# A change to a kernel

A Trainium2 kernel in raw Bass. Each change is traced through the code before it is run; then its result is given, and at the end why.

## The inputs

From the reference program:

~~~python
kernel_name = 'mk_adaln_attn_ffn_d1_seqx_r8_84e520'
~~~

The reference program's inputs, by name, type and shape:

~~~text
x: float32 [32, 32, 512]
itok_B_78_3631: int32 [32]
itok_Bx16_0_63: int32 [32, 16]
itok_B_207_1644: int32 [32]
L0_cond_log_dt: float32 [32]
L0_cond_C: float32 [32, 64, 2]
L0_cond_log_A_real: float32 [32, 64]
L0_cond_A_imag: float32 [32, 64]
L0_cond_D: float32 [32]
L0_attn_w_qkv: float32 [6144, 512]
L0_attn_w_dense: float32 [512, 4096]
L0_cond2_Wq: float32 [4096, 512]
L0_cond2_Wk: float32 [1024, 512]
L0_cond2_Wv: float32 [1024, 512]
L0_cond2_Wo: float32 [512, 4096]
L0_cond2_q_norm_w: float32 [128]
L0_cond2_k_norm_w: float32 [128]
L0_cond2_k_cache: float32 [64, 32, 8, 128]
L0_cond2_v_cache: float32 [64, 32, 8, 128]
L0_ffn_lora_A: float32 [8, 16, 512]
L0_ffn_lora_B: float32 [8, 512, 16]
L0_ffn_W: float32 [512, 512]
L0_ffn_bias: float32 [512]
L0_ffn_lora_weights: float32 [8]
~~~

## The kernel

This version passes the check below. Parts that the changes do not touch are left out, as marked.

~~~python
from contextlib import ExitStack
import numpy as np
import concourse.bass as bass
from concourse import mybir
F32 = mybir.dt.float32
F32R = mybir.dt.float32r
I32 = mybir.dt.int32
ALU = mybir.AluOpType
ACT = mybir.ActivationFunctionType
X = mybir.AxisListType.X
P = 128
B, S, E = 32, 32, 512
# ... lines 13 to 16 left out
HQ, HK, D = 32, 8, 128
G = HQ // HK
N_MODES = 64
PAGES, PSIZE, NPP = 64, 32, 16
CACHE = NPP * PSIZE
KEYS = CACHE + S
# ... lines 23 to 53 left out
C_PART = C_KEYPOS + KEYS
# ... lines 55 to 83 left out
def reduce_angle(step, v, ang, k, row_shift):
    step(v.scalar_tensor_tensor(out=k, in0=ang, scalar=1.0 / TWO_PI, in1=row_shift, op0=ALU.mult, op1=ALU.add))
    step(v.tensor_scalar(k, k, ROUND, ROUND, ALU.add, ALU.subtract))
    for part in PI2:
        step(v.scalar_tensor_tensor(out=ang, in0=k, scalar=-part, in1=ang, op0=ALU.mult, op1=ALU.add))
    step(v.scalar_tensor_tensor(out=ang, in0=row_shift, scalar=TWO_PI, in1=ang, op0=ALU.mult, op1=ALU.add))
    step(v.tensor_scalar(ang, ang, float(np.float32(3.1415925)), float(np.float32(-3.1415925)), ALU.min, ALU.max))
def accurate_exp(step, v, x, r, k, ki):
    step(v.tensor_scalar(x, x, -87.0, 88.0, ALU.max, ALU.min))
    step(v.tensor_scalar(k, x, 1.0 / float(np.log(2.0)), ROUND, ALU.mult, ALU.add))
    step(v.tensor_scalar(k, k, ROUND, None, ALU.subtract))
# ... lines 95 to 102 left out
class Weights:
    def __init__(self, ctx, nc):
        self.raw = ctx.enter_context(nc.sbuf_tensor("w_raw", [P, 2, EC, 5 * D], F32))
        self.hi = ctx.enter_context(nc.sbuf_tensor("w_hi", [P, 2, EC, 5 * D], F32R))
        self.lo = ctx.enter_context(nc.sbuf_tensor("w_lo", [P, 2, EC, 5 * D], F32R))
# ... lines 108 to 112 left out
def ssm_conv(nc, io, cst, x_res, y_hi, y_lo, weights, space):
    with ExitStack() as ctx:
# ... lines 115 to 182 left out
        def _(sp):
# ... lines 184 to 193 left out
            for n in range(2):
                at = (HQ + HK) * D + n * E
                sp.dma_start(weights.raw[:, n, :, 0:E], w_qkv[:, :, at:at + E]).then_inc(v_weights_in, 16)
# ... lines 197 to 212 left out
        def _(pool):
# ... lines 214 to 229 left out
            tt(n_im, t0, t1, ALU.subtract).then_inc(ratio_ready, 1)
# ... lines 231 to 235 left out
        def _(act):
# ... lines 237 to 244 left out
            def take_kernel(g):
                act.wait_ge(kern_done, g + 1)
                nc.scalar.activation(group(kern, g).rearrange("i h j -> i (h j)"), p_kern[:, g, 0:HG * J_STEPS],
                                     ACT.Copy).then_inc(kern_taken, 1)
# ... lines 249 to 253 left out
            for q in range(S // 4):
                act.wait_ge(y_ready, q + 1)
                nc.scalar.activation(four_heads(y_hi[:, :, :], q), four_heads(y_flat, q), ACT.Copy).then_inc(hi_ready, 1)
                if q < EC:
                    for n, c in v_pieces(q):
                        nc.scalar.activation(weights.hi[:, n, c, 0:E], weights.raw[:, n, c, 0:E], ACT.Copy).then_inc(v_weights_hi, 1)
        @block.vector
        def _(v):
# ... lines 262 to 300 left out
            step(v.tensor_tensor(ct_re, t0, t1, ALU.subtract))
# ... lines 302 to 325 left out
            def split_low(q):
                v.wait_ge(hi_ready, q + 1)
                v.tensor_tensor(four_heads(y_lo[:, :, :], q), four_heads(y_flat, q), four_heads(y_hi[:, :, :], q).bitcast(F32),
                                ALU.subtract).then_inc(split_done, 1)
# ... lines 330 to 341 left out
            for q in range(1, S // 4):
                mask_outputs(q)
                split_low(q - 1)
                if q <= EC:
                    for n, c in v_pieces(q - 1):
                        v.wait_ge(v_weights_hi, n * EC + c + 1)
                        v.tensor_tensor(weights.lo[:, n, c, 0:E], weights.raw[:, n, c, 0:E],
                                        weights.hi[:, n, c, 0:E].bitcast(F32), ALU.subtract).then_inc(v_weights_lo, 1)
# ... lines 350 to 376 left out
def three_pass(pe, out, a_hi, a_lo, b_hi, b_lo, start, stop):
    pe.matmul(out, a_hi, b_hi, start=start, stop=False)
    pe.matmul(out, a_hi, b_lo, start=False, stop=False)
    return pe.matmul(out, a_lo, b_hi, start=False, stop=stop)
def gqa(nc, io, cst, x_res, y_hi, y_lo, weights, tables):
    with ExitStack() as ctx:
        sb = lambda name, shape, dt=F32: ctx.enter_context(nc.sbuf_tensor(name, shape, dt))
        sem = lambda name: ctx.enter_context(nc.semaphore(name))
        w_raw, w_hi, w_lo = weights.raw[:, 0], weights.hi[:, 0], weights.lo[:, 0]
        wd_raw, wd_hi, wd_lo = (a[:, 1, :, 0:E] for a in (weights.raw, weights.hi, weights.lo))
        q_t = sb("q_t", [P, B, G, S])
        k_t = sb("k_t", [P, TOK])
        o_hi = sb("o_hi", [P, G, TOK], F32R)
        o_lo = sb("o_lo", [P, G, TOK], F32R)
# ... lines 391 to 397 left out
        p_score = ctx.enter_context(nc.psum_tensor("p_score", [P, 2, 4, P], F32))
# ... lines 399 to 413 left out
        scores_done = sem("scores_done")
        masked = sem("masked")
# ... lines 416 to 430 left out
        QT = 2 * (G + 1)
# ... lines 432 to 438 left out
        second = lambda k: isinstance(k, int) and k == 1
# ... lines 440 to 442 left out
        def _(sp):
            sp.dma_start(w_raw[:, :, 0:E], w_qkv[:, :, 0:E]).then_inc(w_in, 16)
            sp.dma_start(w_raw[:, :, E:5 * D], w_qkv[:, :, HQ * D:HQ * D + D]).then_inc(w_in, 16)
            sp.dma_start(wd_raw[:, :, :], w_dense[:, 0:G, :]).then_inc(wd_in, 16)
# ... lines 447 to 451 left out
            def body(k, first, last):
                q_col, k_col, v_col = sp.snap(k * (G * D) + G * D), sp.snap(k * D + (HQ + 1) * D), sp.snap(k * D)
                d_row = sp.snap(k * G + G)
# ... lines 455 to 457 left out
                if last:
                    sp.wait_ge(w_lo_ready, EC * HK)
                    sp.dma_start(weights.raw[:, 0, :, 0:E], w_next[:, :, 0:E]).then_inc(w_next_in, 16)
                    sp.wait_ge(wd_lo_ready, G * HK)
                    sp.dma_start(weights.raw[:, 1, :, 0:E], w_next[:, :, E:2 * E]).then_inc(w_next_in, 16)
                else:
# ... lines 464 to 466 left out
                    sp.wait_ge(wd_lo_ready, G * (k + 1))
                    sp.dma_start(wd_raw[:, :, :], w_dense[:, bass.ds(d_row, G), :]).then_inc(wd_in, 16)
# ... lines 469 to 472 left out
        def _(act):
            def split_w(k):
                act.wait_ge(w_in, 32 * k + 32)
                act.wait_ge(proj_done, TT if isinstance(k, int) and k == 0 else k * QT + VT)
                nc.scalar.activation(w_hi[:, :, :], w_raw[:, :, :], ACT.Copy).then_inc(w_hi_ready, 1)
            def split_next():
                act.wait_ge(w_next_in, 16)
                act.wait_ge(proj_done, VT + HK * QT)
                nc.scalar.activation(w_hi[:, :, 0:E], w_raw[:, :, 0:E], ACT.Copy).then_inc(w_hi_ready, 1)
            for t in range(VT):
# ... lines 483 to 487 left out
                nc.scalar.activation(v_out[:, t % 2, :], p_proj[:, t % 2, :], ACT.Copy).then_inc(proj_taken, 1)
# ... lines 489 to 491 left out
            def split_values(k, hf):
                act.wait_ge(val_done, 2 * k + hf + 1)
                for j in range(4):
                    nc.scalar.activation(pick(o_hi, hf, j), p_val[:, j, :, :].rearrange("p bg (g s) -> p bg g s", s=S),
                                         ACT.Copy).then_inc(o_hi_ready, 1)
            def split_wd(k):
                act.wait_ge(wd_in, 16 * k + 16)
                if isinstance(k, int) and k == 0:
# ... lines 500 to 502 left out
                for c in range(G):
                    nc.scalar.activation(wd_hi[:, c, :], wd_raw[:, c, :], ACT.Copy).then_inc(wd_hi_ready, 1)
            def body(k, first, last):
                for i in range(QT):
                    act.wait_ge(proj_done, k * QT + VT + i + 1)
                    hf, head = i // (G + 1), i % (G + 1)
                    if head < G:
# ... lines 510 to 512 left out
                    nc.scalar.activation(to, p_proj[:, i % 2, :].rearrange("p (b s) -> p b s", s=S), ACT.Copy).then_inc(proj_taken, 1)
# ... lines 514 to 534 left out
            for i in range(OT):
                act.wait_ge(out_added, (HK - 1) * OT + i + 3)
                at = slice(i // EC * HALF, (i // EC + 1) * HALF)
                nc.scalar.activation(y_hi[:, i % EC, at], x_res[:, i % EC, at], ACT.Copy).then_inc(x_hi_ready, 1)
        @block.vector
        def _(v):
            flat = lambda a: a.rearrange("p a b -> p (a b)")
            def centre(k, hf):
                n = 2 * k + hf + 1
                v.wait_ge(scores_done, n)
                v.transpose(out=flat(probs[:, hf, :, :]), in_=flat(p_score[:, hf, :, :])).then_inc(unfolded, 1)
                v.wait_ge(unfolded, n)
                v.scalar_tensor_tensor(out=probs[:, hf, :, :], in0=probs[:, hf, :, :], scalar=SCALE,
                                       in1=bc(causal, 1, [P, B // 2, S]), op0=ALU.mult, op1=ALU.add).then_inc(masked, 1)
                v.wait_ge(masked, n)
                v.tensor_reduce(top[:, hf, :], probs[:, hf, :, :], X, ALU.max).then_inc(top_ready, 1)
                v.wait_ge(top_ready, n)
                v.tensor_tensor(probs[:, hf, :, :], probs[:, hf, :, :], bc(top[:, hf, :], 2, [P, B // 2, S]),
                                ALU.subtract).then_inc(centred, 1)
            def normalise(k, hf, first):
                n = 2 * k + hf + 1
                v.wait_ge(exp_done, n)
                v.tensor_reduce(total[:, hf, :], probs[:, hf, :, :], X, ALU.add).then_inc(total_ready, 1)
                v.wait_ge(total_ready, n)
                v.reciprocal(total[:, hf, :], total[:, hf, :]).then_inc(inverse_ready, 1)
                v.wait_ge(inverse_ready, n)
                v.tensor_tensor(probs[:, hf, :, :], probs[:, hf, :, :], bc(total[:, hf, :], 2, [P, B // 2, S]),
                                ALU.mult).then_inc(probs_ready, 1)
                v.wait_ge(probs_ready, n)
                if not first:
                    v.wait_ge(val_done, n - 2)
                v.transpose(out=flat(probs_t[:, hf, :, :]), in_=flat(probs[:, hf, :, :])).then_inc(turned, 1)
# ... lines 567 to 570 left out
            def split_values(k, hf):
                for j in range(4):
                    v.wait_ge(o_hi_ready, 8 * k + 4 * hf + j + 1)
                    v.tensor_tensor(pick(o_lo, hf, j), p_val[:, j, :, :].rearrange("p bg (g s) -> p bg g s", s=S),
                                    pick(o_hi, hf, j).bitcast(F32), ALU.subtract).then_inc(o_lo_ready, 1)
            def split_w(k, c):
                cols = slice(0, 5 * D if not isinstance(k, int) or k < HK else E)
                if c == 0:
                    v.wait_ge(w_hi_ready, k + 1)
                v.tensor_tensor(w_lo[:, c, cols], w_raw[:, c, cols], w_hi[:, c, cols].bitcast(F32), ALU.subtract).then_inc(w_lo_ready, 1)
            def split_wd(k):
                for c in range(G):
                    v.wait_ge(wd_hi_ready, G * k + c + 1)
                    v.tensor_tensor(wd_lo[:, c, :], wd_raw[:, c, :], wd_hi[:, c, :].bitcast(F32), ALU.subtract).then_inc(wd_lo_ready, 1)
            def body(k, first, last):
                if first:
                    centre(k, 0)
                    normalise(k, 0, first)
# ... lines 589 to 592 left out
                    normalise(k, 1, first)
# ... lines 594 to 598 left out
                normalise(k, 0, first)
# ... lines 600 to 604 left out
                normalise(k, 1, first)
# ... lines 606 to 621 left out
            def split_x(i):
                v.wait_ge(x_hi_ready, i + 1)
                at = slice(i // EC * HALF, (i // EC + 1) * HALF)
                v.tensor_tensor(y_lo[:, i % EC, at], x_res[:, i % EC, at], y_hi[:, i % EC, at].bitcast(F32), ALU.subtract).then_inc(x_lo_ready, 1)
# ... lines 626 to 631 left out
        def _(pe):
            for t in range(VT):
                if t >= 2:
                    pe.wait_ge(proj_taken, t - 1)
                for c in range(EC):
                    at = slice(t % TT * P, (t % TT + 1) * P)
                    last_mm = three_pass(pe, p_proj[:, t % 2, :], y_hi[:, c, at], y_lo[:, c, at],
                                         weights.hi[:, t // TT, c, 0:E], weights.lo[:, t // TT, c, 0:E],
                                         c == 0, c == EC - 1)
                last_mm.then_inc(proj_done, 1)
            def product_tile(k, i, between=lambda: None, final=False):
# ... lines 643 to 651 left out
                for g in range(G):
                    if i == 0:
                        pe.wait_ge(wd_lo_ready, G * k + g + 1)
                    last_mm = three_pass(pe, p_proj[:, i % 2, :], wd_hi[:, g, to], wd_lo[:, g, to],
                                         o_hi[:, g, at], o_lo[:, g, at], g == 0, g == G - 1)
                last_mm.then_inc(out_done, 1)
            def scores(k, hf, first):
                if not first:
                    pe.wait_ge(unfolded, 2 * k + hf - 1)
                for bg in range(4):
                    for j in range(4):
                        b = hf * B // 2 + 4 * bg + j
                        mm = pe.matmul(p_score[j * S:(j + 1) * S, hf, bg, :], k_t[:, b * S:(b + 1) * S],
                                       q_t[:, b, :, :].rearrange("p g s -> p (g s)"), start=True, stop=True)
                mm.then_inc(scores_done, 1)
            def values(k, hf, first):
                if hf == 0:
                    pe.wait_ge(v_in, 16 * k + 16)
                pe.wait_ge(turned, 2 * k + hf + 1)
                if not (first and hf == 0):
                    pe.wait_ge(o_lo_ready, 8 * k + 4 * hf)
                for n in range(B // 2):
                    bg, j = n // 4, n % 4
                    rows = slice(S * j, S * j + S)
                    mm = pe.matmul(p_val[:, j, bg, :], v_nat[rows, hf * 4 + bg, :], probs_t[rows, hf, bg, :],
                                   start=True, stop=True)
                mm.then_inc(val_done, 1)
            def body(k, first, last):
                for i in range(QT):
                    hf, head = i // (G + 1), i % (G + 1)
                    if second(k) and i == 4:
                        values(0, 1, False)
# ... lines 684 to 686 left out
                    if i == G + 2:
                        scores(k, 0, first)
                    at = slice(hf * HALF, (hf + 1) * HALF)
                    m = slice(head * D, (head + 1) * D)
                    for c in range(EC):
                        if i == 0:
                            pe.wait_ge(w_lo_ready, EC * k + c + 1)
                        last_mm = three_pass(pe, p_proj[:, i % 2, :], w_hi[:, c, m], w_lo[:, c, m],
                                             y_hi[:, c, at], y_lo[:, c, at], c == 0, c == EC - 1)
                    last_mm.then_inc(proj_done, 1)
                if first:
                    pe.wait_ge(proj_taken, k * QT + VT + QT)
                    scores(k, 1, first)
                    values(k, 0, first)
                    return
                for i in range(OT):
                    product_tile(k - 1, i, (lambda: scores(k, 1, first)) if i == 1 else (lambda: None))
                    if i % EC == EC - 1:
                        values(k, i // EC, first)
# ... lines 706 to 708 left out
def _loop(eng, start, end, body):
    with eng.Fori(start, end) as i:
# ... lines 711 to 713 left out
class PageTables:
# ... lines 715 to 738 left out
    def load_keys(self, sp, numbers, which, keys, done, k_pages):
        for j in which:
            sp.dma_start(keys[:, j, :, :].rearrange("p h s -> p (h s)"),
                         k_pages[bass.ds(numbers[j], 1), :, :].rearrange("o d n -> (o d) n")).then_inc(done, 16)
# ... lines 743 to 750 left out
    def load_new(self, sp, b, queries, keys, done, qk):
        mine = qk[bass.ds(b, 1), :, :].rearrange("o d n -> (o d) n")
        sp.dma_start(queries, mine[:, HK * S:(HK + HQ) * S]).then_inc(done, 16)
        sp.dma_start(keys[:, NPP, :, :].rearrange("p h s -> p (h s)"), mine[:, 0:HK * S]).then_inc(done, 16)
# ... lines 755 to 765 left out
def cached_qkv(nc, io, cst, x_res, x_hi, x_lo, weights, tables):
    with ExitStack() as ctx:
        sb = lambda name, shape, dt=F32: ctx.enter_context(nc.sbuf_tensor(name, shape, dt))
        sem = lambda name: ctx.enter_context(nc.semaphore(name))
        w_raw, w_hi, w_lo = (a[:, :, :, 0:E] for a in (weights.raw, weights.hi, weights.lo))
# ... lines 771 to 815 left out
        def _(sp):
            def load_w(n, slot, col):
                if not (isinstance(n, int) and n == 2):
# ... lines 819 to 850 left out
        def _(act):
            for t in range(PAIR):
# ... lines 853 to 858 left out
                nc.scalar.activation(v_out[:, t % 2, :], p_tile[:, t % 4, :], ACT.Copy).then_inc(tile_taken, 1)
            def split_hi(n, slot, c):
                if c == 0:
                    act.wait_ge(w_in[slot], 8 * (n - slot))
                    act.wait_ge(tile_done, (n - 1) * TT)
                nc.scalar.activation(w_hi[:, slot, c, :], w_raw[:, slot, c, :], ACT.Copy).then_inc(hi_piece, 1)
            def put(m, i):
                u = (m - 1) * PAIR + i
                act.wait_ge(turned, u + 1)
                if not (isinstance(u, int) and u < 4):
# ... lines 869 to 871 left out
                nc.scalar.activation(stage[:, i % 4, :, :, :].rearrange("p b h s -> p h b s"),
                                     p_turn[:, i % 2, :, :].rearrange("p h (b s) -> p h b s", s=S), ACT.Copy).then_inc(staged, 1)
            def body(m, first, last):
                for i in range(PAIR):
# ... lines 876 to 886 left out
                    if 1 <= i % TT <= EC and not (last and i >= TT):
                        split_hi(2 * m + 1 + i // TT, (1 + i // TT) % 2, i % TT - 1)
# ... lines 889 to 892 left out
        def _(pool):
            def split_lo(n, slot, c):
                pool.wait_ge(hi_piece, (n - 1) * EC + c + 1)
                nc.gpsimd.tensor_tensor(w_lo[:, slot, c, :], w_raw[:, slot, c, :], w_hi[:, slot, c, :].bitcast(F32),
                                        ALU.subtract).then_inc(lo_piece, 1)
            for n in range(1, 3):
                for c in range(EC):
                    split_lo(n, n % 2, c)
# ... lines 901 to 904 left out
            def tiles(m, first, last):
                for i in range(PAIR):
# ... lines 907 to 910 left out
                    if 1 <= i % TT <= EC and not (last and i >= TT):
                        split_lo(2 * m + 1 + i // TT, (1 + i // TT) % 2, i % TT - 1)
# ... lines 913 to 920 left out
        def _(v):
            step = Chain(v, step_s)
            def split_hi(n, slot, c):
                if c == 0 and n == 2:
                    v.wait_ge(w_in[slot], 16)
                    v.wait_ge(tile_done, TT)
                v.tensor_copy(w_hi[:, slot, c, :], w_raw[:, slot, c, :]).then_inc(hi_piece, 1)
            for c in range(EC):
                split_hi(1, 1, c)
# ... lines 930 to 951 left out
            def scale_and_rotate(m, i, key):
# ... lines 953 to 957 left out
                if not (isinstance(u, int) and u < 4):
# ... lines 959 to 970 left out
            for c in range(EC):
                split_hi(2, 0, c)
# ... lines 973 to 975 left out
        def _(pe):
            def project(m, i):
                t = m * PAIR + i
                if i % TT == 0 and not (isinstance(t, int) and t == 0):
                    pe.wait_ge(lo_piece, (2 * m + i // TT) * EC)
                if not (isinstance(t, int) and t < 4):
                    pe.wait_ge(tile_taken, t - 3)
                rows = slice(i % TT * P, (i % TT + 1) * P)
                for c in range(EC):
                    mm = three_pass(pe, p_tile[:, i % 4, :], x_hi[:, c, rows], x_lo[:, c, rows],
                                    w_hi[:, i // TT, c, :], w_lo[:, i // TT, c, :], c == 0, c == EC - 1)
                mm.then_inc(tile_done, 1)
            def turn(m, i):
                u = (m - 1) * PAIR + i
                pe.wait_ge(rotated, u + 1)
                if not (isinstance(u, int) and u < 2):
# ... lines 992 to 1008 left out
class OutputWeights:
    def __init__(self, ctx, nc):
        self.raw = ctx.enter_context(nc.sbuf_tensor("wo_raw", [P, 2, G, E], F32))
        self.hi = ctx.enter_context(nc.sbuf_tensor("wo_hi", [P, 2, G, E], F32R))
        self.lo = ctx.enter_context(nc.sbuf_tensor("wo_lo", [P, 2, G, E], F32R))
        self.out_stored = [ctx.enter_context(nc.semaphore(f"out_stored{i}")) for i in range(2)]
        self.head_0 = ctx.enter_context(nc.sbuf_tensor("o_head_0", [P, B, G * S], F32))
def cached_attention(nc, io, cst, x_res, wo, tables):
    with ExitStack() as ctx:
        sb = lambda name, shape, dt=F32: ctx.enter_context(nc.sbuf_tensor(name, shape, dt))
        sem = lambda name: ctx.enter_context(nc.semaphore(name))
        NEW = 4
        keys = (tables.keys_0, sb("keys_1", [P, NPP + 1, HK, S]))
        vals = sb("vals", [P, 2, NPP // 4, HK * D])
        vals_new = sb("vals_new", [P, 2, HK // NEW, D])
# ... lines 1024 to 1030 stand in the diff
        probs_n = sb("probs4_n", [P, 2, NEW, S])
        low = sb("low", [P, 4])
        wait_carrier = sb("wait_carrier", [P, 4])
        pool_carrier = sb("pool_carrier", [P, 4])
        total = sb("total4", [P, 4])
        inverse = sb("inverse4", [P, 4])
        probs_t = sb("probs4_t", [P, 2, 4, P])
        probs_nt = sb("probs4_nt", [P, 2, P])
        p_score = ctx.enter_context(nc.psum_tensor("p4_score", [P, 3 * E], F32))
        p_turn = ctx.enter_context(nc.psum_tensor("p4_turn", [P, 4, P], F32))
        p_val = ctx.enter_context(nc.psum_tensor("p4_val", [P, NEW, E], F32))
        ident = cst[:, C_ID:C_ID + P]
        kq_in = (tables.kq_in_0, sem("kq_in1"))
        v_new_in = [sem(f"v_new_in{i}") for i in range(2)]
        vals_gathered = [sem(f"vals_gathered{i}") for i in range(2)]
# ... lines 1046 to 1051 left out
        k_hi_ready = sem("k4_hi_ready")
        k_lo_ready = sem("k4_lo_ready")
        scores_done = sem("scores4_done")
        masked = sem("masked4")
# ... lines 1056 to 1066 left out
        out_stored = wo.out_stored
        wo_in = sem("wo_in")
        wo_hi_ready = sem("wo_hi_ready")
# ... lines 1070 to 1072 left out
        RB = 2 * HK
# ... lines 1074 to 1076 left out
        LAST = B // 2 - 1
        QUADS = RB // NEW
        LONG, SHORT = 9 * PSIZE, 8 * PSIZE
        ENDS = (slice(0, LONG), slice(SHORT, KEYS))
        MIDDLES = (slice(LONG, KEYS), slice(0, SHORT))
        FROM = (E - LONG, E + KEYS - LONG)
        score_at = lambda n, part: p_score[:, FROM[n] + part.start:FROM[n] + part.stop]
# ... lines 1084 to 1090 left out
        def _(sp):
            def store(m, slot):
                sp.wait_ge(out_ready, 2 * m + slot + 1)
                b = sp.snap(2 * m + slot) if not isinstance(m, int) else 2 * m + slot
                sp.dma_start(o_dram[bass.ds(b, 1), :, :].rearrange("o d n -> (o d) n"), outs[:, slot, :]).then_inc(out_stored[slot], 16)
                sp.dma_start(wo.head_0[:, bass.ds(b, 1), :].rearrange("p o n -> p (o n)"), outs[:, slot, 0:G * S]).then_inc(out_stored[slot], 16)
            def body(m, first):
                for slot in range(2):
                    b = 2 * m + slot
                    done = kq_in[slot]
# ... lines 1101 to 1105 left out
                    if not first:
                        sp.wait_ge(k_lo_ready, (b - 1) * SPLITS)
                    if not (first and slot == 0):
                        tables.load_new(sp, b, queries[:, slot, :], keys[slot], done, qk)
                        tables.load_keys(sp, numbers, range(NPP), keys[slot], done, k_pages)
# ... lines 1111 to 1117 left out
            sp.dma_start(wo.raw[:, :, :, :], io["w_o_t"][0:2 * G * P, :].rearrange("(s g p) n -> p s g n", s=2, p=P)).then_inc(wo_in, 16)
# ... lines 1119 to 1121 left out
        def _(pool):
            v_flat = v_pages.rearrange("o t n -> (o t) n")
            def gather(to, rows, source, done):
                pool.indirect_dma_start(to, None, source, bass.IndirectOffsetOnAxis(ap=rows, axis=0)).then_inc(done, 16)
# ... lines 1126 to 1129 left out
            def body(m, first):
                for slot in range(2):
                    b = 2 * m + slot
                    if not first:
                        pool.wait_ge(val_done, (b - 1) * HK)
                    if not (first and slot == 0):
                        row = pool.snap(b) if not first else b
                        if not first:
                            hold_wait(0)
                        nc.gpsimd.tensor_copy(rows_now[:, slot, :], rows[:, bass.ds(row, 1), :].rearrange("p o n -> p (o n)")).then_inc(rows_placed, 1)
                        pool.wait_ge(rows_placed, b + 1)
                        hold_wait(1)
                    for n in range(NPP // 4):
                        gather(vals[:, slot, n, :], rows_now[:, slot, n:n + 1], v_flat, vals_gathered[slot])
# ... lines 1144 to 1149 stand in the diff
                what(m - 1, RB + i)
        @block.scalar
        def _(act):
            def split_hi(m, i):
                r = m * RB + i
                slot, k = i // HK, i % HK
                if k == 0:
# ... lines 1157 to 1167 stand in the diff
                nc.scalar.activation(probs[:, i % 8, :], probs[:, i % 8, :], ACT.Exp, bias=low[:, i % 4:i % 4 + 1],
                                     scale=-1.0, accum_out=total[:, i % 4:i % 4 + 1]).then_inc(exp_done, 1)
            def take_turned(m, i):
                r = m * RB + i
                act.wait_ge(turned, r + 1)
                if not (isinstance(r, int) and r < 2):
                    act.wait_ge(val_done, r - 1)
                nc.scalar.activation(probs_t[:, i % 2, :, :], p_turn[:, :, :], ACT.Copy).then_inc(turned_taken, 1)
            def gather_new(m, i):
                if i % NEW == NEW - 1:
                    q = i // NEW
                    n = m * QUADS + q
                    act.wait_ge(probs_ready, m * RB + i + 1)
                    if not (isinstance(n, int) and n < 2):
                        act.wait_ge(new_turned, n - 1)
                    nc.scalar.activation(probs_n[:, q % 2, :, :], probs[:, q % 2 * NEW:(q % 2 + 1) * NEW, CACHE:KEYS],
                                         ACT.Copy).then_inc(new_gathered, 1)
            def take_turned_new(m, q):
                n = m * QUADS + q
                act.wait_ge(new_turned, n + 1)
                if not (isinstance(n, int) and n < 2):
                    act.wait_ge(new_done, 2 * m + q // 2)
                nc.scalar.activation(probs_nt[:, q % 2, :], p_val[:, 0, (2 + q % 2) * P:(3 + q % 2) * P], ACT.Copy).then_inc(new_taken, 1)
            def take_values(m, slot):
                act.wait_ge(new_done, 2 * m + slot + 1)
                if not (isinstance(m, int) and m == 0):
                    act.wait_ge(out_stored[slot], 32 * m)
                nc.scalar.activation(outs[:, slot, :].rearrange("p (f h n) -> p f h n", f=2, h=NEW),
                                     p_val[:, :, 0:2 * P].rearrange("p h (f n) -> p f h n", f=2), ACT.Copy).then_inc(out_ready, 1)
            def late(m, i):
                take_turned(m, i)
                if i % NEW == NEW - 1:
                    take_turned_new(m, i // NEW)
# ... lines 1201 to 1226 stand in the diff
            v.wait_ge(tables.len_ready, 1)
            def make_mask(m, slot):
                b = 2 * m + slot
                v.tensor_scalar(mask[:, slot, :], cst[:, C_KEYPOS:C_KEYPOS + KEYS], len_f[:, bass.ds(b, 1)], BIG,
                                ALU.is_ge, ALU.mult).then_inc(mask_ready, 1)
            def split_lo(m, i):
                slot, k = i // HK, i % HK
                if k == 0:
                    return
                if k in QUERY_AT:
                    v.wait_ge(q_hi_ready, 4 * m + 2 * slot + (1 if k == 1 else 2))
# ... lines 1238 to 1249 stand in the diff
                    v.wait_ge(new_turned, m * QUADS + i // NEW - 1)
                v.memset(wait_carrier[:, i % 4:i % 4 + 1], 0.0)
                v.tensor_tensor_reduce(out=probs[:, i % 8, :], in0=score_at(i % 2, slice(0, KEYS)), in1=mask[:, i // HK, :],
                                       scale=1.0, scalar=3e38, op0=ALU.add, op1=ALU.min,
                                       accum_out=low[:, i % 4:i % 4 + 1]).then_inc(masked, 1)
            def normalise(m, i):
                r = m * RB + i
                v.wait_ge(exp_done, r + 1)
                v.reciprocal(inverse[:, i % 4:i % 4 + 1], total[:, i % 4:i % 4 + 1]).then_inc(inverse_ready, 1)
# ... lines 1259 to 1301 stand in the diff
                if not (isinstance(r, int) and r < 1):
                    pe.wait_ge(turned_taken, r)
                for n in range(4):
                    mm = pe.transpose(p_turn[:, n, :], probs[:, i % 8, n * P:(n + 1) * P], ident)
                mm.then_inc(turned, 1)
                if i % NEW == NEW - 1:
                    pe.wait_ge(new_gathered, m * QUADS + i // NEW + 1)
                    half = i // NEW % 2
                    pe.matmul(p_val[:, 0, (2 + half) * P:(3 + half) * P], probs_n[:, i // NEW % 2, :, :].rearrange("p h s -> p (h s)"), ident,
                              start=False, stop=True, skip_group_check=True).then_inc(new_turned, 1)
            def values(m, i):
                r = m * RB + i
                slot, k, q, h = i // HK, i % HK, i // NEW, i % NEW
                n = m * QUADS + q
                if k == 0:
                    pe.wait_ge(vals_gathered[slot], VALS * m + VALS)
                    pe.wait_ge(v_new_in[slot], 16 * m + 16)
                pe.wait_ge(turned_taken, r + 1)
                if k == 0 and not (isinstance(n, int) and n < 1):
                    pe.wait_ge(out_ready, 2 * m + slot)
                half = q % 2
                for c in range(4):
                    mm = pe.matmul(p_val[:, h, half * P:(half + 1) * P], vals[:, slot, c, k * D:(k + 1) * D], probs_t[:, i % 2, c, :],
                                   start=(c == 0 and half == 0), stop=False, skip_group_check=True)
                mm.then_inc(val_done, 1)
                if k == HK - 1:
                    pe.wait_ge(new_taken, n + 1)
                    for a in range(HK):
                        at, f = slice(a % NEW * S, (a % NEW + 1) * S), a // NEW
# ... lines 1331 to 1346 stand in the diff
        sem = lambda name: ctx.enter_context(nc.semaphore(name))
        o_odd = sb("o_odd", [P, B, G * S])
        o_raw = (wo.head_0, o_odd)
        o_hi = sb("o5_hi", [P, B, G * S], F32R)
        o_lo = sb("o5_lo", [P, B, G * S], F32R)
        w_raw, w_hi, w_lo = wo.raw, wo.hi, wo.lo
        y3 = sb("y3", [P, EC, TOK])
        lora_a = sb("lora_a", [P, E])
        lora_b = sb("lora_b", [P, E])
        lora_c = sb("lora_c", [P, 1])
        w_ffn = sb("w_ffn", [P, EC, E])
        bias = sb("bias", [P, EC])
        p_out = ctx.enter_context(nc.psum_tensor("p_out", [P, 4, E], F32))
        p_lora = ctx.enter_context(nc.psum_tensor("p_lora", [P, 4, E], F32))
# ... lines 1361 to 1393 left out
        def _(sp):
            for slot in range(2):
                sp.wait_ge(wo.out_stored[slot], 32 * B // 2)
# ... lines 1397 to 1403 left out
            def body(m, first, last):
                for slot in range(2):
                    k = 2 * m + slot
                    oc, wr = sp.snap(k * P + 2 * P), sp.snap(k * G + 2 * G)
                    if not (first and slot == 0):
                        sp.wait_ge(w_lo_ready, k)
                    sp.dma_start(w_raw[:, slot, :, :], w_o[:, bass.ds(wr, G), :]).then_inc(w_in[slot], 16)
# ... lines 1411 to 1421 left out
        def _(act):
            def body(m, first, last):
                for slot in range(2):
# ... lines 1425 to 1429 left out
                    if not start:
                        nc.scalar.activation(w_hi[:, slot, :, :], w_raw[:, slot, :, :], ACT.Copy).then_inc(w_hi_ready, 1)
                    if not start:
                        act.wait_ge(o_in[slot], 16 * (m + slot))
                    for hf in range(2):
                        if start:
                            for i in range(2):
                                act.wait_ge(wo.out_stored[i], 16 * (hf + 1) * B // 2)
                        if start and hf == 0:
                            for g in range(G):
                                at = slice(g * S, (g + 1) * S)
                                nc.scalar.activation(o_hi[:, halves[0], at], o_raw[0][:, halves[0], at], ACT.Copy).then_inc(first_hi, 1)
# ... lines 1442 to 1444 left out
                        nc.scalar.activation(o_hi[:, halves[hf], :], o_raw[slot][:, halves[hf], :], ACT.Copy).then_inc(o_hi_ready, 1)
# ... lines 1446 to 1448 left out
            nc.scalar.activation(w_hi[:, 0, :, :], w_ffn[:, :, :], ACT.Copy).then_inc(ffn_hi_ready, 1)
            for i in range(OT):
# ... lines 1451 to 1453 left out
                nc.scalar.activation(y_part(o_hi, i), y3[:, i % EC, tokens[i // EC]], ACT.Copy).then_inc(y_hi_ready, 1)
        @block.gpsimd
        def _(pool):
            def split_lo(m, slot):
                pool.wait_ge(w_hi_ready, 2 * m + slot)
                nc.gpsimd.tensor_tensor(w_lo[:, slot, :, :], w_raw[:, slot, :, :], w_hi[:, slot, :, :].bitcast(F32),
                                        ALU.subtract).then_inc(w_lo_ready, 1)
            def body(m):
                for slot in range(2):
                    split_lo(m, slot)
            split_lo(0, 1)
            _loop(pool, 1, PAIRS, body)
        @block.vector
        def _(v):
            def split_o(k, slot, hf):
                v.wait_ge(o_hi_ready, 2 * k + hf)
                v.tensor_tensor(o_lo[:, halves[hf], :], o_raw[slot][:, halves[hf], :], o_hi[:, halves[hf], :].bitcast(F32),
                                ALU.subtract).then_inc(o_lo_ready, 1)
            def split_y(i):
                v.wait_ge(y_hi_ready, i + 1)
                v.tensor_tensor(y_part(o_lo, i), y3[:, i % EC, tokens[i // EC]], y_part(o_hi, i).bitcast(F32),
                                ALU.subtract).then_inc(y_lo_ready, 1)
            def body(m, first, last):
                for slot in range(2):
                    k = 2 * m + slot
                    for i in range(OT):
# ... lines 1480 to 1485 left out
                        if last and slot == 1:
                            if i < EC:
                                v.wait_ge(ffn_hi_ready, 1)
                                v.tensor_tensor(w_lo[:, 0, i, :], w_ffn[:, i, :], w_hi[:, 0, i, :].bitcast(F32), ALU.subtract).then_inc(ffn_lo_ready, 1)
# ... lines 1490 to 1493 left out
            for g in range(G):
                at = slice(g * S, (g + 1) * S)
                v.wait_ge(first_hi, g + 1)
                v.tensor_tensor(o_lo[:, halves[0], at], o_raw[0][:, halves[0], at], o_hi[:, halves[0], at].bitcast(F32),
                                ALU.subtract).then_inc(first_lo, 1)
            v.wait_ge(first_lo, G)
# ... lines 1500 to 1518 left out
        def _(pe):
            def body(m, first, last):
                for slot in range(2):
# ... lines 1522 to 1524 left out
                    for i in range(OT):
# ... lines 1526 to 1531 left out
                        for g in range(G):
# ... lines 1533 to 1535 left out
                            mm = three_pass(pe, p_out[:, i % 4, :], w_hi[:, slot, g, to], w_lo[:, slot, g, to],
                                            o_hi[:, bs, gs], o_lo[:, bs, gs], g == 0, g == G - 1)
# ... lines 1538 to 1545 left out
            for i in range(OT):
# ... lines 1547 to 1551 left out
                for c in range(EC):
                    to = slice(i % EC * P, (i % EC + 1) * P)
                    mm = three_pass(pe, p_out[:, i % 4, :], w_hi[:, 0, c, to], w_lo[:, 0, c, to],
# ... lines 1555 to 1588 left out
def build(nc, io):
# ... lines 1590 to 1595 left out
    with ExitStack() as ctx:
# ... lines 1597 to 1606 left out
        wo = OutputWeights(ctx, nc)
        cached_attention(nc, io, cst, x_res, wo, tables)
        output_ffn(nc, io, x_res, wo)
# ... lines 1610 to 1621 left out
~~~

## The check

Each version is built for the chip and then run in the instruction-level simulator with its race detector on. The run must end, and the outputs must be finite and agree with the reference within bounds. A version can fail by a data race, a semaphore race, a deadlock, NaN or inf, wrong values, a read of memory that it has not written, or a refusal by the build. The simulator fills memory that was never written with NaN and refuses most reads of bytes that still belong to an earlier tile.

## Change 1, to the kernel above

~~~diff
--- before.py
+++ after.py
@@ -1024,7 +1024,8 @@
         queries, outs = x_res[:, 0:2, :], x_res[:, 2:4, :]
         q_hi = sb("q4_hi", [P, 2, HQ * S], F32R)
         q_lo = sb("q4_lo", [P, 2, HQ * S], F32R)
-        k_hi, k_lo = (a[:, 1, :, :].rearrange("p (r g) e -> p r (g e)", r=2)[:, :, 0:KEYS] for a in (wo.hi, wo.lo))
+        of_round = lambda a, i: a[:, i % 4 // 2, :, :].rearrange("p (r g) e -> p r (g e)", r=2)[:, i % 2, 0:KEYS]
+        k_hi, k_lo = (lambda i: of_round(wo.hi, i)), (lambda i: of_round(wo.lo, i))
         rows, rows_now = tables.rows, tables.rows_now
         mask = sb("mask", [P, 2, KEYS])
         probs = sb("probs4", [P, 8, KEYS])
@@ -1144,6 +1145,8 @@
             body(0, True)
             _loop(pool, 1, B // 2, lambda m: body(m, False))
         def step_of(m, i, first, what):
+            if i >= RB:
+                return
             if i >= 0:
                 what(m, i)
             elif not first:
@@ -1157,11 +1160,11 @@
                     return
                 if k == 1:
                     act.wait_ge(kq_in[slot], LOADS * m + LOADS)
-                if not (isinstance(r, int) and r < 2):
-                    act.wait_ge(scores_done, r - 1)
+                if not (isinstance(r, int) and r < 4):
+                    act.wait_ge(scores_done, r - 3)
                 if k in QUERY_AT:
                     nc.scalar.activation(q_hi[:, slot, QUERY_AT[k]], queries[:, slot, QUERY_AT[k]], ACT.Copy).then_inc(q_hi_ready, 1)
-                nc.scalar.activation(k_hi[:, i % 2, :].rearrange("p (n s) -> p n s", s=S), keys[slot][:, :, k, :], ACT.Copy).then_inc(k_hi_ready, 1)
+                nc.scalar.activation(k_hi(i).rearrange("p (n s) -> p n s", s=S), keys[slot][:, :, k, :], ACT.Copy).then_inc(k_hi_ready, 1)
             def exponent(m, i):
                 r = m * RB + i
                 act.wait_ge(masked, r + 1)
@@ -1201,26 +1204,28 @@
             def later(m, i):
                 if i % HK == HK - 1:
                     take_values(m, i // HK)
+            def pair(m, i, first):
+                step_of(m, i - 1, first, split_hi)
+                step_of(m, i - 7, first, late)
+                step_of(m, i - 5, first, exponent)
+                step_of(m, i, first, split_hi)
+                step_of(m, i - 4, first, exponent)
+                step_of(m, i - 5, first, gather_new)
+                step_of(m, i - 6, first, late)
+                step_of(m, i - 9, first, later)
             def body(m, first):
-                for i in range(RB):
-                    split_hi(m, i)
-                    step_of(m, i - 4, first, late)
-                    step_of(m, i - 2, first, exponent)
-                    step_of(m, i - 3, first, gather_new)
-                    step_of(m, i - 5, first, later)
+                for i in range(0, RB, 2):
+                    pair(m, i, first)
             body(0, True)
             _loop(act, 1, B // 2, lambda m: body(m, False))
-            for i in range(RB, RB + 5):
-                if i - 4 < RB:
-                    late(LAST, i - 4)
-                if i - 2 < RB:
-                    exponent(LAST, i - 2)
-                if i - 3 < RB:
-                    gather_new(LAST, i - 3)
-                later(LAST, i - 5)
-                if i < RB + G:
+            for i in range(RB, RB + 10, 2):
+                pair(LAST, i, False)
+                if i >= RB + 4:
                     act.wait_ge(wo_in, 16)
-                    nc.scalar.activation(wo.hi[:, 0, i - RB, :], wo.raw[:, 0, i - RB, :], ACT.Copy).then_inc(wo_hi_ready, 1)
+                    act.wait_ge(scores_done, B * HK)
+                    for g in range(2 if i < RB + 8 else 0):
+                        n = i - RB - 4 + g
+                        nc.scalar.activation(wo.hi[:, 0, n, :], wo.raw[:, 0, n, :], ACT.Copy).then_inc(wo_hi_ready, 1)
         @block.vector
         def _(v):
             v.memset(pool_carrier[:, :], 1.0).then_inc(carrier_ready, 1)
@@ -1238,12 +1243,11 @@
                     v.tensor_tensor(q_lo[:, slot, QUERY_AT[k]], queries[:, slot, QUERY_AT[k]],
                                     q_hi[:, slot, QUERY_AT[k]].bitcast(F32), ALU.subtract).then_inc(q_lo_ready, 1)
                 v.wait_ge(k_hi_ready, splits_to(m, i))
-                v.tensor_tensor(k_lo[:, i % 2, :].rearrange("p (n s) -> p n s", s=S), keys[slot][:, :, k, :],
-                                k_hi[:, i % 2, :].rearrange("p (n s) -> p n s", s=S).bitcast(F32), ALU.subtract).then_inc(k_lo_ready, 1)
+                v.tensor_tensor(k_lo(i).rearrange("p (n s) -> p n s", s=S), keys[slot][:, :, k, :],
+                                k_hi(i).rearrange("p (n s) -> p n s", s=S).bitcast(F32), ALU.subtract).then_inc(k_lo_ready, 1)
             def mask_scores(m, i):
                 r = m * RB + i
                 if i % HK == 0:
-                    make_mask(m, i // HK)
                     v.wait_ge(mask_ready, 2 * m + i // HK + 1)
                 v.wait_ge(scores_done, r + 1)
                 if i % NEW == 0 and not (isinstance(r, int) and r < 8):
@@ -1259,43 +1263,56 @@
                 v.wait_ge(inverse_ready, r + 1)
                 v.tensor_scalar(probs[:, i % 8, :], probs[:, i % 8, :], inverse[:, i % 4:i % 4 + 1], None,
                                 ALU.mult).then_inc(probs_ready, 1)
+            def pair(m, i, first):
+                step_of(m, i - 5, first, mask_scores)
+                step_of(m, i - 4, first, mask_scores)
+                step_of(m, i - 1, first, split_lo)
+                step_of(m, i - 5, first, normalise)
+                step_of(m, i, first, split_lo)
+                if i % HK == 0 and i < RB:
+                    make_mask(m, i // HK)
+                step_of(m, i - 4, first, normalise)
             def body(m, first):
-                for i in range(RB):
-                    step_of(m, i - 2, first, mask_scores)
-                    step_of(m, i - 3, first, normalise)
-                    split_lo(m, i)
+                for i in range(0, RB, 2):
+                    pair(m, i, first)
             both(body, v)
-            for i in range(RB, RB + 3):
-                if i - 2 < RB:
-                    mask_scores(LAST, i - 2)
-                normalise(LAST, i - 3)
+            for i in range(RB, RB + 6, 2):
+                pair(LAST, i, False)
             for g in range(G):
                 v.wait_ge(wo_hi_ready, g + 1)
                 v.tensor_tensor(wo.lo[:, 0, g, :], wo.raw[:, 0, g, :], wo.hi[:, 0, g, :].bitcast(F32), ALU.subtract).then_inc(wo_lo_ready, 1)
         @block.tensor
         def _(pe):
-            def scores(m, i):
-                r = m * RB + i
+            def product(m, i, part):
                 slot, k = i // HK, i % HK
-                end, middle = ENDS[i % 2], MIDDLES[i % 2]
+                if k == 0:
+                    return pe.matmul(score_at(i % 2, part), queries[:, slot, 0:P],
+                                     keys[slot][:, part.start // S:part.stop // S, 0, :], start=True, stop=True)
+                return three_pass(pe, score_at(i % 2, part), q_hi[:, slot, k * P:(k + 1) * P], q_lo[:, slot, k * P:(k + 1) * P],
+                                  k_hi(i)[:, part], k_lo(i)[:, part], True, True)
+            def operands(m, i):
+                slot, k = i // HK, i % HK
                 if k == 0:
                     pe.wait_ge(kq_in[slot], LOADS * m + LOADS)
                 else:
                     if k in QUERY_AT:
                         pe.wait_ge(q_lo_ready, 4 * m + 2 * slot + (1 if k == 1 else 2))
                     pe.wait_ge(k_lo_ready, splits_to(m, i))
-                def product(part):
-                    if k == 0:
-                        return pe.matmul(score_at(i % 2, part), queries[:, slot, 0:P],
-                                         keys[slot][:, part.start // S:part.stop // S, 0, :], start=True, stop=True)
-                    return three_pass(pe, score_at(i % 2, part), q_hi[:, slot, k * P:(k + 1) * P], q_lo[:, slot, k * P:(k + 1) * P],
-                                      k_hi[:, i % 2, part], k_lo[:, i % 2, part], True, True)
-                if not (isinstance(r, int) and r < 2):
+            def odd_scores(m, i):
+                r = m * RB + i
+                operands(m, i)
+                if not (isinstance(r, int) and r < 3):
                     pe.wait_ge(masked, r - 1)
-                product(end)
-                if not (isinstance(r, int) and r < 1):
-                    pe.wait_ge(masked, r)
-                product(middle).then_inc(scores_done, 1)
+                product(m, i, ENDS[1])
+                pe.wait_ge(masked, r)
+                return product(m, i, MIDDLES[1])
+            def even_scores(m, i, first):
+                r = m * RB + i
+                operands(m, i)
+                done = product(m, i, MIDDLES[0])
+                if not (first and i == 0):
+                    done.then_inc(scores_done, 1)
+                product(m, i, ENDS[0]).then_inc(scores_done, 1)
             def transposes(m, i):
                 r = m * RB + i
                 pe.wait_ge(probs_ready, r + 1)
@@ -1331,16 +1348,24 @@
                         mm = pe.matmul(p_val[:, a % NEW, f * P:(f + 1) * P], vals_new[at, slot, f, :], probs_nt[at, f, :],
                                        start=False, stop=True, skip_group_check=True)
                     mm.then_inc(new_done, 1)
+            def pair(m, i, first):
+                step_of(m, i - 1, first, odd_scores)
+                if i < RB:
+                    even_scores(m, i, first)
+                step_of(m, i - 3, first, transposes)
+                step_of(m, i - 4, first, values)
+                step_of(m, i - 2, first, transposes)
+                step_of(m, i - 3, first, values)
             def body(m, first):
-                for i in range(RB):
-                    scores(m, i)
-                    step_of(m, i - 2, first, transposes)
-                    step_of(m, i - 3, first, values)
+                for i in range(0, RB, 2):
+                    pair(m, i, first)
             both(body, pe)
-            for i in range(RB, RB + 3):
-                if i - 2 < RB:
-                    transposes(LAST, i - 2)
-                values(LAST, i - 3)
+            odd_scores(LAST, RB - 1).then_inc(scores_done, 1)
+            for i in range(RB, RB + 4, 2):
+                step_of(LAST, i - 3, False, transposes)
+                step_of(LAST, i - 4, False, values)
+                step_of(LAST, i - 2, False, transposes)
+                step_of(LAST, i - 3, False, values)
 def output_ffn(nc, io, x_res, wo):
     with ExitStack() as ctx:
         sb = lambda name, shape, dt=F32: ctx.enter_context(nc.sbuf_tensor(name, shape, dt))
~~~

### Trace

1. The diff, hunk by hunk.
- `of_round`, `k_hi(i)`, `k_lo(i)`: from two buffers in `wo.hi/lo[:, 1]` to four over both slots, indexed `i % 4`.
- `step_of`: returns for `i >= RB`.
- ACT `split_hi`: waits `scores_done` at r-3 from r = 4.
- ACT `pair`: new order, lags 1, 7, 5, 0, 4, 5, 6, 9; the epilogue fills `wo.hi[:, 0]` after `scores_done >= B * HK`.
- DVE `split_lo` uses the new buffers; `make_mask` leaves `mask_scores`; new `pair`.
- PE: `odd_scores` and `even_scores` on the three `p_score` banks, with `scores_done` incremented in `even_scores`; new `pair` for transposes and values; new epilogue.

2. Buffers. `wo.hi` is [P, 2, 4, 512]. One slot seen as r = 2 gives two rows of 1024, and 544 are used. Rounds 0, 1, 2, 3 take (slot, r) = (0,0), (0,1), (1,0), (1,1). Does ACT overwrite a buffer still being read? Round r reuses that of r-4 and waits `scores_done >= r - 3`, so rounds 0..r-4 are finished. DVE's read of the old `k_hi` precedes the PE through `k_lo_ready`. Every index `i` is a Python int, so the shapes are legal.

3. PSUM banks. `FROM` = (224, 768). `ENDS[0]` covers columns 224..511 (bank 0), `MIDDLES[0]` 512..767 and `MIDDLES[1]` 768..1023 (both bank 1), `ENDS[1]` 1024..1311 (bank 2). The Trainium skill says two engines on one bank and quadrant at once are an error.
- `odd_scores` for r = 1 writes bank 2, then waits `masked >= 1` (round 0 read), then writes bank 1.
- `even_scores` for round 2 writes bank 1 and increments `scores_done` to 2, then writes bank 0 and increments to 3.
- DVE starts round 1 at count 2 and reads banks 1 and 2 while the PE writes bank 0. Round 3 writes bank 2 after `masked >= 2` and bank 1 after `masked >= 3`.
The Trainium skill states that matmuls complete in program order, so the count on the middle product covers the odd round. No collision.

4. Count of `scores_done`: the first even round gives 1, the other 127 even rounds give 2 each, and the last `odd_scores(LAST, RB - 1).then_inc(scores_done, 1)` gives 1: total 256 = `B * HK`. The epilogue's `wo.hi[:, 0]` writes therefore follow every read of `k_hi`. `wo_hi_ready` rises at i = 20 (pieces 0, 1) and 22 (pieces 2, 3): 4 = G.

5. DVE side. `make_mask(0, 0)` runs in pair 0 and `mask_scores(0)` in pair 4 (i-4 = 0). Slot 1 is made in pair 8 and used in pair 12. On the next m, pair 0 has already masked rounds 11 and 12, so slot 0's old mask is free. `low[:, i % 4]`: `mask_scores(r)` comes a pair or more after `normalise(r - 4)`, which waited on `exp_done`. `probs` reuse is held by `new_turned`. These close.

6. Slot waits across engines. Per pair the PE issues odd(i-1), even(i), transposes(i-3), values(i-4), transposes(i-2), values(i-3). ACT issues split_hi(i-1), late(i-7), exponent(i-5), split_hi(i), exponent(i-4), gather_new(i-5), late(i-6), later(i-9). Ordinary rounds: ACT pair i `late(i - 7)` needs transposes(i-7), third in PE pair i-4; that needs normalise(i-7) from DVE pair i-2 and late(i-8) from ACT pair i-2. `late(i - 6)` needs transposes(i-6), fifth in PE pair i-4, which needs `turned_taken` from late(i-7). No cycle there.

7. Does the batch boundary close as well? There `values` has another wait: `if k == 0 and not (isinstance(n, int) and n < 1): pe.wait_ge(out_ready, 2 * m + slot)`. For m = 0, i = 8: slot 1, k = 0, q = 2, n = 2, so the PE waits `out_ready >= 1`. The printed increment of `out_ready` is in `take_values`, called by `later` at `i % HK == HK - 1`; the first one needed is `later(0, 7)`.

8. Place of each. On the PE, `values(0, 8)` is the call with i-4 = 8, in pair 12. That pair runs transposes(9), values(8), transposes(10), values(9). On ACT, `later(0, 7)` has i-9 = 7, so i = 16, which is pair 0 of m = 1: `step_of(1, -9, ...)` gives `later(0, 7)`. Just before it the same pair runs `step_of(m, i - 6, first, late)`, that is `late(0, 10)`.

9. `late(0, 10)` calls `take_turned(0, 10)`: `act.wait_ge(turned, r + 1)` with r = 10 asks `turned >= 11`. The increment `mm.then_inc(turned, 1)` is on the last of the four transposes in each `transposes`. When the PE stands at `values(0, 8)`, rounds 0..9 are transposed and `turned` is 10 at most. Number 11 comes from `transposes(0, 10)`, which is `step_of(m, i - 2, first, transposes)` of pair 12, behind `values(0, 8)` in the PE's stream.

10. So the PE waits for `out_ready >= 1` from ACT's `later(0, 7)`; ACT waits before it for `turned >= 11`; that increment is behind the PE's wait. Could another path release it? `turned` starts at 0 and gets one per `transposes`. The wait on `out_ready` sits in the PE's own stream, so transposes(10) is not issued past it. `scores_done` and `masked` are already met at this point: `even_scores(12)` precedes in pair 12, and ACT's exponents of rounds 11 and 12 need that.

11. Check against the earlier order, to test the arithmetic. There ACT ran `late(i - 4)` and `later(i - 5)`: `later(7)` came at i = 12 after `late(8)`, and the PE issued transposes(8) at i = 10, before values(8) at i = 11. The margin was one round. Now ACT asks for round 10 before `later(7)`, while the PE places only transposes(9) ahead of values(8). The constants in step 8 stand.

12. Remaining places. SP's key reload waits `k_lo_ready` of the last split of batch b-2. That split follows `scores_done >= r - 3`, hence that batch's k = 0 product is over. The drain loops reach every round: late(15) at i = 22, later(15) at i = 24, PE values(15) at i = 18. No fault there.

13. Weighing: buffers, banks, counts and masks close. The cycle between `values(0, 8)`, `late(0, 10)` and `later(0, 7)` is met on every schedule, at the first batch boundary, in the second batch. Forecast: the PE and ACT stop there, DVE and the DMA queues starve behind them, and the run ends in a deadlock.

Verdict before the run: it deadlocks (chance of passing: 3 in 100).

### Result

The version deadlocked.

~~~text
DeadlockException: Deadlock detected!
simulate(): machine quiescent with 25 timeline(s) still parked — deadlock:
  Core 0: PE waits for ACT, ACT waits for PE.
  The program has branches, so an instruction said to be still to come may never run.
  Core 0: PE is stuck at I-7428 (Matmult, kernel.py:1341): out4_ready (Sem220) is 0 and must be >= 1. ACT I-6535 (Activation, kernel.py:1198) would add 1, but comes 4 instructions after I-6524, where ACT is stuck; 3 more instructions would add to it.
  Core 0: ACT is stuck at 
~~~

## Trying a fix

Steps 7 to 10 found this fault: PE's line, `out4_ready` 0 against 1 at kernel.py:1341, is `values(0, 8)`; the activation at 1198 is `take_values`. ACT's own line is cut after "stuck at", leaving `turned >= 11` to the trace. Lag 7 puts `later(0, 7)` after `late(0, 8)`.

~~~diff
--- before.py
+++ after.py
@@ -1213,5 +1213,5 @@
                 step_of(m, i - 5, first, gather_new)
                 step_of(m, i - 6, first, late)
-                step_of(m, i - 9, first, later)
+                step_of(m, i - 7, first, later)
             def body(m, first):
                 for i in range(0, RB, 2):
~~~

In ACT pair 14, `late(7)` and `late(8)` need `transposes(7)` and `transposes(8)`, both in PE pair 10, ahead of `values(8)` in pair 12. `values(7)` then gives `new_done`, so `later(7)` can run. Odd lag 7 still meets rounds 7 and 15, the last at i = 22, and four `out_ready` places per two batches keep their order. The left-out SP lines and a fault hidden behind the first stop remain the risk. Chance of passing: 84 in 100.

The patched version passed the check.

The run confirms that the cycle is gone and the check holds; the patched version was not run on a chip. It cures the fault and gives up only the later place of `take_values`; the drain's pair at i = 24 now issues no `step_of` work, only its waits. "four `out_ready` places per two batches" is wrong as a count of increments: `take_values` gives one per batch, two per two batches.

## Why change 1 failed

The rule comes from the code: each stream blocks at its own wait, so whatever ACT needs from the PE before it signals has to be issued by the PE ahead of the PE's wait. Before the change, `later(i - 5)` followed `late(i - 4)`, so only round 8 was asked for. The Trainium skill's hang guide names an unsatisfiable set of semaphore waits as a cause of hangs, so a chip would hang too (not run).

The trace in hindsight. The forecast was right, by the real cause. Steps 7 to 10 decided it and hold. The message settles the PE's half; ACT's exact wait rests on the code, and the passing of the patched version, which moves only `later`, bears it out. Step 11's margin of one round holds: the earlier order asked for round 8, and the PE issued `transposes(9)` before `values(8)`. The patched version supports steps 2 to 5 as far as a simulator run can.

To carry over. When the lags of steps in a software pipeline across engines change, recheck the waits met only at a batch boundary, here `out_ready`: list the waits that the signalling engine must pass first, and confirm that whatever they need from the waiting engine, directly or through another engine, is issued ahead of its wait.
